# A change to a kernel

A Trainium2 kernel in raw Bass for eight cores. Each change is traced through the code before it is run; then its result is given, and at the end why.

## The inputs

From the reference program:

~~~python
kernel_name = 'mk_seq_postln_d1_jaxref_1024_0453b4'
def setup_inputs(seed: int = 0):
    np.random.seed(seed)
    _w = jnp.asarray
    def _L0_attn_setup():
        import jax, jax.numpy as jnp
        import numpy as np
        D_MODEL = 1024
        N_HEADS = 16
        D_LATENT = 256
        HEAD_DIM = D_MODEL // N_HEADS
        def apply_rope(x):
            B, T, H, D = x.shape
            inv_freq = 1.0 / 10000.0 ** (jnp.arange(0, D, 2, dtype=jnp.float32) / D)
            t = jnp.arange(T, dtype=jnp.float32)
            freqs = t[:, None] * inv_freq[None, :]
            sin_f = jnp.sin(freqs)[None, :, None, :]
            cos_f = jnp.cos(freqs)[None, :, None, :]
            x1, x2 = jnp.split(x, 2, axis=-1)
            return jnp.concatenate([x1 * cos_f - x2 * sin_f, x1 * sin_f + x2 * cos_f], axis=-1)
        key = jax.random.key(seed)
        ks = jax.random.split(key, 10)
        B, T = (4, 4096)
        s = lambda fan_in: 1.0 / np.sqrt(fan_in)
        return {'x': jax.random.normal(ks[0], (B, T, D_MODEL), dtype=jnp.float32), 'Wq': jax.random.normal(ks[1], (D_MODEL, D_MODEL), dtype=jnp.float32) * s(D_MODEL), 'bq': jnp.zeros((D_MODEL,), jnp.float32), 'Wdown': jax.random.normal(ks[2], (D_MODEL, D_LATENT), dtype=jnp.float32) * s(D_MODEL), 'bdown': jnp.zeros((D_LATENT,), jnp.float32), 'Wup': jax.random.normal(ks[3], (D_LATENT, 2 * D_MODEL), dtype=jnp.float32) * s(D_LATENT), 'bup': jnp.zeros((2 * D_MODEL,), jnp.float32), 'Wout': jax.random.normal(ks[4], (D_MODEL, D_MODEL), dtype=jnp.float32) * s(D_MODEL), 'bout': jnp.zeros((D_MODEL,), jnp.float32)}
    _L0_attn_in = _L0_attn_setup()
    def _L0_ffn_setup():
        import jax, jax.numpy as jnp
        import numpy as np
        DIM = 1024
        HIDDEN = 3072
        SCALE = 1.0 / 127.0
        def _dequant(w_int, dtype):
            return w_int.astype(dtype) * jnp.asarray(SCALE, dtype)
        key = jax.random.key(seed)
        k_x, k_g, k_u, k_d = jax.random.split(key, 4)
        x = jax.random.normal(k_x, (4, 2048, DIM), dtype=jnp.float32)
        w_gate = jax.random.randint(k_g, (HIDDEN, DIM), -127, 128, dtype=jnp.int32)
        w_up = jax.random.randint(k_u, (HIDDEN, DIM), -127, 128, dtype=jnp.int32)
        w_down = jax.random.randint(k_d, (DIM, HIDDEN), -127, 128, dtype=jnp.int32)
        return {'x': x, 'w_gate': w_gate, 'w_up': w_up, 'w_down': w_down}
    _L0_ffn_in = _L0_ffn_setup()
    _d = {
        "L0_attn_x": _L0_attn_in["x"],
        "L0_attn_Wq": _L0_attn_in["Wq"],
        "L0_attn_bq": _L0_attn_in["bq"],
        "L0_attn_Wdown": _L0_attn_in["Wdown"],
        "L0_attn_bdown": _L0_attn_in["bdown"],
        "L0_attn_Wup": _L0_attn_in["Wup"],
        "L0_attn_bup": _L0_attn_in["bup"],
        "L0_attn_Wout": _L0_attn_in["Wout"],
        "L0_attn_bout": _L0_attn_in["bout"],
        "L0_ffn_w_gate": _L0_ffn_in["w_gate"],
        "L0_ffn_w_up": _L0_ffn_in["w_up"],
        "L0_ffn_w_down": _L0_ffn_in["w_down"],
    }
    _x0 = _d["L0_attn_x"]
    _d["L0_attn_x"] = jax.random.normal(jax.random.fold_in(jax.random.key(seed), 1), (4, 8192, 1024), dtype=_x0.dtype)
    del _x0
    return _d
~~~

## The kernel

This version passes the check below. Parts that the changes do not touch are left out, as marked.

~~~python
# ... lines 1 to 4 stand in the diff
from concourse.bass_utils import run_bass_kernel_spmd
F32 = mybir.dt.float32
BF16 = mybir.dt.bfloat16
I32 = mybir.dt.int32
U16 = mybir.dt.uint16
AF = mybir.ActivationFunctionType
ALU = mybir.AluOpType
AX = mybir.AxisListType
NCORES = 8
D = 1024
NH = 16
HD = 64
DL = 256
FF = 3072
TPC = 4096
ST = 512
NST = TPC // ST
XC = D // 128
NCH = TPC // 128
MT = FF // 128
EPS = 1e-5
SCL_FF = 1.0 / (127.0 * 127.0)
EXP_SET = "natural_log_exp_and_others"
SILU_SET = "silu_and_others"
HPOS = ([16, 17, 18, 19] + [12, 13] + [20, 21, 22, 23] + [14, 15] + [8, 9, 10, 11] +
        [0, 1, 2, 3] + [4, 5, 6, 7])
HALVES = [
    ([("lat", 0, 0), ("lat", 1, 0)], [("q", 0, 0), ("v", 0, 0), ("v", 0, 1)]),
    ([("q", 1, 0), ("v", 1, 0), ("v", 1, 1)], [("q", 2, 0), ("q", 3, 0)]),
    ([("q", 4, 0), ("k", 0, 0), ("k", 1, 0)],
     [("v", 2, 0), ("q", 5, 0), ("k", 2, 0), ("v", 2, 1), ("k", 3, 0)]),
# ... lines 36 to 58 stand in the diff
    x_d = nc.dram_tensor("x", [TPC, D], F32, kind="ExternalInput")
    wq_d = nc.dram_tensor("wq", [128, 8192], F32, kind="ExternalInput")
    wdl_d = nc.dram_tensor("wdl", [128, 2048], F32, kind="ExternalInput")
    wupk_d = nc.dram_tensor("wupk", [128, 2048], F32, kind="ExternalInput")
    wupv_d = nc.dram_tensor("wupv", [128, 2048], F32, kind="ExternalInput")
    wout_d = nc.dram_tensor("wout", [128, 8192], F32, kind="ExternalInput")
    wg_d = nc.dram_tensor("wg", [128, 24576], I32, kind="ExternalInput")
    wu_d = nc.dram_tensor("wu", [128, 24576], I32, kind="ExternalInput")
    wdn_d = nc.dram_tensor("wdn", [128, 24576], I32, kind="ExternalInput")
    bias_d = nc.dram_tensor("bias", [128, 48], F32, kind="ExternalInput")
    bv_d = nc.dram_tensor("bv", [128, D], F32, kind="ExternalInput")
    bout_d = nc.dram_tensor("bout", [128, D], F32, kind="ExternalInput")
    id_d = nc.dram_tensor("idm", [128, 128], F32, kind="ExternalInput")
    y_d = nc.dram_tensor("y", [TPC, D], F32, kind="ExternalOutput")
    v_s = nc.dram_tensor("v_s", [NCH, 128, D], BF16)
    x1_s = nc.dram_tensor("x1_s", [TPC, D], BF16)
    x1t_s = nc.dram_tensor("x1t_s", [NST, 128, 4 * D], BF16)
    ctx = contextlib.ExitStack()
    E = ctx.enter_context
    with ctx:
# ... lines 79 to 84 left out
        wdl = sb("wdl", U0 + 16384, 2048, BF16)
        wupk = sb("wupk", U0 + 20480, 2048, BF16)
        wupv = sb("wupv", U0 + 24576, 2048, BF16)
        xT = [sb(f"xT{i}", U0 + 28672 + 8192 * i, 4096, BF16) for i in range(2)]
        lat = sb("lat", U0 + 45056, 1024, BF16)
# ... lines 90 to 103 left out
        V = [sb(f"V{i}", O0 + 12288 + 2048 * i, 1024, BF16) for i in range(2)]
        PT = [sb(f"PT{i}", O0 + 16384 + 4096 * i, 2048, BF16) for i in range(2)]
        avn = [sb(f"avn{i}", O0 + 24576 + 2048 * i, 1024, BF16) for i in range(2)]
        x1 = [sb(f"x1_{i}", O0 + 28672 + 2048 * i, 1024, BF16) for i in range(2)]
        x1t = [sb(f"x1t{i}", O0 + 32768 + 2048 * i, 1024, BF16) for i in range(2)]
        bout = sb("bout_sb", O0 + 36864, 1024, F32)
# ... lines 110 to 117 left out
        rc2 = sb("rc2", O0 + 47808, 32, F32)
        T0 = O0 + 51200
        st6 = [sb(f"st6_{i}", T0 + 64 * i, 12, F32) for i in range(2)]
        mv = [sb(f"mv{i}", T0 + 128 + 32 * i, 2, F32) for i in range(2)]
        rstd = [sb(f"rstd{i}", T0 + 192 + 32 * i, 1, F32) for i in range(2)]
        nmb = [sb(f"nmb{i}", T0 + 256 + 32 * i, 1, F32) for i in range(2)]
        vep = sb("vep", T0 + 320, 1, F32)
        bvt = sb("bvt", T0 + 384, 1024, F32)
        h = sb("h", O0, 12288, BF16)
        x1Tb1 = sb("x1Tb1", O0 + 24576, 4096, BF16)
        x1k = [sb(f"x1k{i}", O0 + 32768 + 2048 * i, 1024, BF16) for i in range(2)]
        r2 = [sb(f"r2_{i}", O0 + 36864 + 4096 * i, 1024, F32) for i in range(3)]
        sil = [sb(f"sil{i}", O0 + 49152 + 1024 * i, 512, BF16) for i in range(2)]
        x1Tb = [x1Tb0, x1Tb1]
        vtok = [vtok0, vtok1]
        bq, bk, bdl = bias[:, 0:16], bias[:, 16:32], bias[:, 32:34]
        par, eps, mhalf = bias[:, 34:36], bias[:, 36:37], bias[:, 37:38]
        S = E(nc.psum_tensor("S", [128, 2048], F32))
        PR = [E(nc.psum_tensor(f"PR{i}", [128, 512], F32)) for i in range(3)]
        X = E(nc.psum_tensor("X", [128, 512], F32))
# ... lines 138 to 144 stand in the diff
        d_wg = sem("d_wg")
        d_wu = [sem(f"d_wu{k}") for k in range(8)]
        d_wdn = [sem(f"d_wdn{k}") for k in range(8)]
        d_xp = [sem(f"d_xp{k}") for k in range(4)]
        d_xk = [sem(f"d_xk{i}") for i in range(3)]
        d_vs, d_v = [sem("d_vs0"), sem("d_vs1")], [sem("d_v0"), sem("d_v1")]
        d_x1, d_x1t = [sem("d_x10"), sem("d_x11")], [sem("d_x1t0"), sem("d_x1t1")]
        d_x1T, d_x1k = [sem("d_x1T0"), sem("d_x1T1")], [sem("d_x1k0"), sem("d_x1k1")]
        d_y = [sem(f"d_y{i}") for i in range(3)]
        p_pr, p_s, p_av, p_wo, p_t = (sem("p_pr"), sem("p_s"), sem("p_av"), sem("p_wo"),
                                      sem("p_t"))
        p_g, p_u, p_dn = sem("p_g"), sem("p_u"), sem("p_dn")
        a_pr, a_s, a_ex, a_av, a_t = (sem("a_pr"), sem("a_s"), sem("a_ex"), sem("a_av"),
                                      sem("a_t"))
        a_sil, a_y = sem("a_sil"), sem("a_y")
        v_z, v_odd = sem("v_z"), sem("v_odd")
        v_pr, v_cp, v_mx, v_sum, v_rc, v_pt = (
            sem("v_pr"), sem("v_cp"), sem("v_mx"), sem("v_sum"), sem("v_rc"), sem("v_pt"))
        v_wo, v_bn, v_mv = sem("v_wo"), sem("v_bn"), sem("v_mv")
        v_h, v_r2, v_bn2, v_mv2 = sem("v_h"), sem("v_r2"), sem("v_bn2"), sem("v_mv2")
        g_xb, g_sub, g_p, g_rs, g_st = (sem("g_xb"), sem("g_sub"), sem("g_p"), sem("g_rs"),
# ... lines 166 to 200 stand in the diff
                        pe.wait_ge(d_wq[a], 16)
                        x3 = x[:, :].rearrange("p (c k f t) -> p c f k t", c=8, k=4, f=2)
                        for e in range(2):
                            for c in range(8):
                                o = a * 1024 + c * 128 + e * 64
                                for hf in range(2):
                                    mm = pe.matmul(
                                        PR[n % 3][64 * hf:64 * hf + 64, 256 * e:256 * e + 256],
                                        wq[:, o:o + 64], x3[:, c, hf],
# ... lines 210 to 216 stand in the diff
                                o = a * 256 + c * 128 + e * 64
                                for hf in range(2):
                                    mm = pe.matmul(
                                        PR[n % 3][64 * hf:64 * hf + 64, 256 * e:256 * e + 256],
                                        wupk[:, o:o + 64], l3[:, c, hf],
# ... lines 222 to 237 stand in the diff
                    if c >= 3:
                        pe.wait_ge(a_av, c - 2)
                    if c >= 4:
                        pe.wait_ge(v_wo, 2 * (c - 3))
                    for g in range(8):
                        col = ck * 1024 + g * 128
                        for hf in range(2):
                            o = ((g // 4) * 2 + hf) * 512 + (g % 4) * 128
                            mm = pe.matmul(S[:, o:o + 128],
                                           Q[st % 2][64 * hf:64 * hf + 64, col:col + 128],
                                           K[st % 2][64 * hf:64 * hf + 64, col:col + 128],
                                           start=True, stop=True)
                    mm.then_inc(p_s, 1)
                def weigh_values(c):
                    pe.wait_ge(v_pt, 4 * (c + 1))
                    pe.wait_ge(d_v[c % 2], 16 * (c // 2 + 1))
# ... lines 254 to 258 left out
                    for g in range(8):
                        for hf in range(2):
                            b = ((g // 4) * 2 + hf) * 4 + g % 4
                            n = hf * 8 + g
                            mm = pe.matmul(S[64 * hf:64 * hf + 64, g * 128:(g + 1) * 128],
                                           V[c % 2][:, n * 64:(n + 1) * 64],
                                           PT[c % 2][:, b * 128:(b + 1) * 128],
                                           start=True, stop=True)
                    mm.then_inc(p_av, 1)
                def project_out(c):
# ... lines 269 to 275 left out
                    for hf in range(2):
                        for j in range(8):
                            mm = pe.matmul(S[:, 1024 + hf * 512:1536 + hf * 512],
# ... lines 279 to 281 left out
                        mm.then_inc(p_wo, 1)
                def turn(c):
# ... lines 284 to 286 left out
                    if c == 0:
                        pe.wait_ge(d_id, 16)
                    xo = X[:, :].bitcast(BF16)
                    for j in range(8):
                        mm = pe.transpose(xo[:, j * 128:(j + 1) * 128],
                                          x1[c % 2][:, j * 128:(j + 1) * 128], ident[:, :])
                    mm.then_inc(p_t, 1)
                def gate_up(n):
                    st, m = n // MT, n % MT
                    x = x1Tb[st % 2][:, :].rearrange("p (k j t) -> p k j t", k=4, j=8)
                    if m == 0:
# ... lines 298 to 305 stand in the diff
                        mm = pe.matmul(PR[2 * n % 3][:, :],
                                       wg[:, m * 1024 + j * 128:m * 1024 + (j + 1) * 128],
                                       x[:, :, j, :], start=(j == 0), stop=(j == 7))
                    mm.then_inc(p_g, 1)
                    if st == 0 and m % 3 == 0:
                        pe.wait_ge(d_wu[m // 3], 48)
                    if n >= 1:
                        pe.wait_ge(a_sil, n)
                    for j in range(8):
                        mm = pe.matmul(PR[(2 * n + 1) % 3][:, :],
                                       wu[:, m * 1024 + j * 128:m * 1024 + (j + 1) * 128],
                                       x[:, :, j, :], start=(j == 0), stop=(j == 7))
                    mm.then_inc(p_u, 1)
                KORD = list(range(9, MT)) + list(range(9))
                def down(n):
                    t, hf = n // 2 % 4, n % 2
                    if n == 0:
                        pe.wait_ge(a_av, NCH)
                        pe.wait_ge(v_wo, 2 * NCH)
                    if n >= 4:
                        pe.wait_ge(v_r2, n - 3)
                    for j, k in enumerate(KORD):
                        if n == 0 and k % 3 == 0:
                            pe.wait_ge(d_wdn[k // 3], 48)
                        if n % 8 == 0:
                            pe.wait_ge(v_h, MT * (n // 8) + max(KORD[:j + 1]) + 1)
                        o = HPOS[k] * 512 + t * 128
                        mm = pe.matmul(DB[n % 4], h[:, o:o + 128],
# ... lines 334 to 343 stand in the diff
                        weigh_values(i - 2)
                    if i >= 3:
                        project_out(i - 3)
                    for u in then:
                        project(*u)
                    if i >= 4:
                        turn(i - 4)
                weigh_values(NCH - 2)
                project_out(NCH - 3)
                gate_up(0)
                turn(NCH - 4)
# ... lines 355 to 364 left out
                for st in range(NST):
# ... lines 366 to 370 left out
            def _(act):
                def evict(n, st, kind, a, b):
                    src = PR[n % 3]
                    act.wait_ge(p_pr, n + 1)
                    if kind == "lat":
                        act.activation(lat[:, a * 512:(a + 1) * 512], src[:, :], AF.Identity,
                                       bias=bdl[:, a:a + 1]).then_inc(a_pr, 1)
                    else:
                        dst, bs = (Q, bq) if kind == "q" else (K, bk)
# ... lines 380 to 385 left out
                        op.then_inc(a_pr, 1)
# ... lines 387 to 400 left out
                def collect(c):
                    act.wait_ge(p_av, c + 1)
# ... lines 403 to 417 left out
                                   AF.Copy).then_inc(a_t, 1)
                def finish_tile(n):
                    act.wait_ge(g_st2, n + 1)
                    act.activation(r2[n % 3][:, :], r2[n % 3][:, :], AF.Identity,
                                   bias=nmb[n % 2][:, :], scale=rstd[n % 2][:, :]
                                   ).then_inc(a_y, 1)
                def silu(n):
                    act.wait_ge(p_g, n + 1)
                    if n >= 2:
                        act.wait_ge(v_h, n - 1)
                    act.activation(sil[n % 2][:, :], PR[2 * n % 3][:, :], AF.Silu,
# ... lines 429 to 440 stand in the diff
                    if i >= 5:
                        turned(i - 5)
# ... lines 443 to 449 stand in the diff
                collect(NCH - 2)
                silu(0)
                turned(NCH - 4)
                collect(NCH - 1)
                silu(1)
                turned(NCH - 3)
                silu(2)
                turned(NCH - 2)
                silu(3)
                silu(4)
                turned(NCH - 1)
                for st in range(NST):
                    for m in range(5 if st == 0 else 0, MT):
                        silu(MT * st + m)
                    for n in range(max(4 * st - 1, 0), 4 * st + 3):
                        finish_tile(n)
                finish_tile(4 * NST - 1)
            @blk.vector
            def _(ve):
                def evict(n, st, kind, a, b):
                    ve.wait_ge(p_pr, n + 1)
                    if kind == "v":
                        c = 4 * st + a
                        if c >= 2 and b == 0:
                            ve.wait_ge(d_vs[c % 2], 128 * (c // 2))
                        ve.tensor_tensor(vtok[c % 2][:, b * 512:(b + 1) * 512], PR[n % 3][:, :],
                                         bvt[:, b * 512:(b + 1) * 512], ALU.add
                                         ).then_inc(v_pr, 1)
                        return
                    dst, bs = (Q, bq) if kind == "q" else (K, bk)
                    o = dst[st % 2][:, :].rearrange("p (n g t) -> p g n t", g=16, t=2)
                    b2 = bs[:, 2 * a:2 * a + 2].unsqueeze(2).unsqueeze(3)
                    ve.tensor_tensor(o[:, 2 * a:2 * a + 2],
                                     PR[n % 3][:, :].rearrange("p (g n t) -> p g n t", g=2, t=2),
                                     b2.broadcast_to([128, 2, 128, 2]), ALU.add).then_inc(v_pr, 1)
                def pick_odd(c, b):
                    i_ = S[32 * b:32 * b + 32, :].rearrange("p (n b g t) -> p n b g t",
                                                            b=4, g=16, t=2)
                    o = Sc[c % 2][32 * b:32 * b + 32, :].rearrange("p (n g) -> p n g", g=16)
                    k = odd[32 * b:32 * b + 32, :].rearrange("p (n g) -> p n g", g=16)
# ... lines 490 to 506 left out
                def turn(c, b):
                    if b == 0:
                        ve.wait_ge(g_p, c + 1)
                        if c >= 2:
                            ve.wait_ge(p_av, c - 1)
# ... lines 512 to 529 left out
                        ve.wait_ge(v_wo, 2 * c + hf + 1)
                        ve.bn_stats(st6[0][:, 6 * hf:6 * hf + 6],
                                    x[:, hf * 512:(hf + 1) * 512]).then_inc(v_bn, 1)
                def scale_of(c):
                    ve.wait_ge(v_bn, 2 * (c + 1))
                    if c >= 2:
                        ve.wait_ge(g_st, c - 1)
                    ve.bn_aggr(mv[c % 2][:, :], st6[0][:, :].rearrange("p (a b) -> p a b", b=6)
                               ).then_inc(v_mv, 1)
                ve.memset(PT[0][:, :], 0.0).then_inc(v_z, 1)
                ve.memset(PT[1][:, :], 0.0).then_inc(v_z, 1)
                ve.wait_ge(d_c, 16)
# ... lines 542 to 551 stand in the diff
                        pick_odd(i, 0)
                    if i >= 1:
                        inverse(i - 1)
                    if i >= 0:
                        for b in range(1, 4):
                            pick_odd(i, b)
                    for u in early[:1]:
                        evict(*u)
                    if i >= 0:
                        largest(i)
                    for u in early[1:]:
                        evict(*u)
# ... lines 564 to 574 left out
                    if i % 4 == 1:
# ... lines 576 to 578 left out
                        for u in late:
                            evict(*u)
                    else:
                        for u in late[:1]:
# ... lines 583 to 585 left out
                        for u in late[1:2]:
# ... lines 587 to 589 left out
                        for u in late[2:]:
                            evict(*u)
                def hidden(n):
# ... lines 593 to 595 left out
                    if n == 0:
                        ve.wait_ge(p_av, NCH - 1)
                    elif n == 6:
                        ve.wait_ge(p_av, NCH)
                    elif n == 12:
                        ve.wait_ge(g_x1, NCH - 2)
                    elif n == 16:
                        ve.wait_ge(g_x1, NCH - 1)
                    elif n == 20:
# ... lines 605 to 608 left out
                    ve.tensor_tensor(h[:, o:o + 512], PR[(2 * n + 1) % 3][:, :], sil[n % 2][:, :],
# ... lines 610 to 619 left out
                for hf in range(2):
                    residual(NCH - 2, hf)
                spread(NCH - 2)
                scale_of(NCH - 2)
                hidden(1)
                for hf in range(2):
                    residual(NCH - 1, hf)
                spread(NCH - 1)
                scale_of(NCH - 1)
                for st in range(NST):
                    for m in range(2 if st == 0 else 0, MT):
                        hidden(MT * st + m)
                    if st == 0:
                        ve.wait_ge(g_xb, NCH)
                        ve.wait_ge(a_ex, NCH)
                        ve.wait_ge(d_vs[1], 128 * (NCH // 2))
                    for t in range(4):
                        n = 4 * st + t
                        r = r2[n % 3]
                        ve.wait_ge(d_x1k[n % 2], 16 * (n // 2 + 1))
                        if n >= 3:
                            ve.wait_ge(d_y[n % 3], 16 * (n // 3))
                        for hf in range(2):
                            ve.wait_ge(p_dn, 2 * n + hf + 1)
                            ve.scalar_tensor_tensor(
                                r[:, hf * 512:(hf + 1) * 512], DB[(2 * n + hf) % 4], SCL_FF,
                                x1k[n % 2][:, hf * 512:(hf + 1) * 512], ALU.mult,
                                ALU.add).then_inc(v_r2, 1)
                            ve.wait_ge(v_r2, 2 * n + hf + 1)
                            if n >= 1 and hf == 0:
                                ve.wait_ge(v_mv2, n)
                            ve.bn_stats(st6[1][:, 6 * hf:6 * hf + 6],
                                        r[:, hf * 512:(hf + 1) * 512]).then_inc(v_bn2, 1)
                        ve.wait_ge(v_bn2, 2 * (n + 1))
                        if n >= 2:
                            ve.wait_ge(g_st2, n - 1)
                        ve.bn_aggr(mv[n % 2][:, :], st6[1][:, :].rearrange("p (a b) -> p a b", b=6)
                                   ).then_inc(v_mv2, 1)
# ... lines 658 to 672 stand in the diff
                            sp.wait_ge(g_x1, c - 2)
                        sp.dma_start(xk[c % 3][:, :], x_d[c * 128:(c + 1) * 128, :]
                                     ).then_inc(d_xk[c % 3], 16)
                    if 0 <= i - 4 < NCH:
                        c = i - 4
                        sp.wait_ge(g_x1, c + 1)
                        sp.dma_start(x1_s[c * 128:(c + 1) * 128, :], x1[c % 2][:, :]
                                     ).then_inc(d_x1[c % 2], 16)
                    if 0 <= i - 5 < NCH:
                        c = i - 5
# ... lines 683 to 699 stand in the diff
                        sp.dma_start(x1Tb0[:, :], x1t_s[0, :, :]).then_inc(d_x1T[0], 16)
                def residual_in(n):
                    if n >= 2:
                        sp.wait_ge(v_r2, 2 * (n - 1))
                    sp.dma_start(x1k[n % 2][:, :], x1_s[n * 128:(n + 1) * 128, :]
                                 ).then_inc(d_x1k[n % 2], 16)
                def tile_out(n):
                    sp.wait_ge(a_y, n + 1)
                    sp.dma_start(y_d[n * 128:(n + 1) * 128, :], r2[n % 3][:, :]
                                 ).then_inc(d_y[n % 3], 16)
                for b in range(2):
                    sp.wait_ge(d_x1[b], 16 * (NCH // 2))
                    sp.wait_ge(d_x1t[b], 16 * (NCH // 2))
                sp.wait_ge(p_t, NCH)
                for st in range(NST):
                    if st + 1 < NST:
                        if st:
                            sp.wait_ge(p_u, MT * st)
                        sp.dma_start(x1Tb[(st + 1) % 2][:, :], x1t_s[st + 1, :, :]
                                     ).then_inc(d_x1T[(st + 1) % 2], 16)
                    residual_in(4 * st)
                    residual_in(4 * st + 1)
                    if st:
                        tile_out(4 * st - 1)
                    for t in range(3):
                        if t < 2:
                            residual_in(4 * st + t + 2)
                        tile_out(4 * st + t)
                tile_out(4 * NST - 1)
                for b in range(3):
                    sp.wait_ge(d_y[b], 16 * ((4 * NST - b + 2) // 3))
            @blk.gpsimd
# ... lines 732 to 758 stand in the diff
                gp.wait_ge(d_bo, 16)
                def add_bias(c):
                    gp.wait_ge(d_xk[c % 3], 16 * (c // 3 + 1))
                    gp.tensor_tensor(xk[c % 3][:, :], xk[c % 3][:, :], bout[:, :],
                                     ALU.add).then_inc(g_xb, 1)
                def probs(c):
                    e4 = Eb[:, :].rearrange("p (n g) -> p n g", g=16).unsqueeze(3)
                    r4 = rc2[:, :].rearrange("p (n e) -> p n e", e=2).unsqueeze(2)
                    gp.wait_ge(v_rc, c + 1)
                    gp.tensor_tensor(rc2[:, :].rearrange("p (n e) -> p n e", e=2),
                                     rc[:, :].unsqueeze(2).broadcast_to([128, 16, 2]),
                                     par.unsqueeze(1).broadcast_to([128, 16, 2]),
# ... lines 771 to 784 left out
                                     ALU.subtract).then_inc(g_sub, 1)
                def scale_of(c):
                    m = mv[c % 2]
                    gp.wait_ge(v_mv, c + 1)
                    if c >= 2:
                        gp.wait_ge(g_x1, c - 1)
                    gp.tensor_tensor(vep[:, :], m[:, 1:2], eps, ALU.add).then_inc(g_ve, 1)
                    gp.wait_ge(g_ve, c + 1)
                    gp.tensor_tensor(rstd[c % 2][:, :], vep[:, :], mhalf, ALU.pow).then_inc(g_rs, 1)
                    gp.wait_ge(g_rs, c + 1)
                    gp.tensor_scalar(nmb[c % 2][:, :], m[:, 0:1], rstd[c % 2][:, :], -1.0, ALU.mult,
                                     ALU.mult).then_inc(g_st, 1)
                def normalise(c):
                    gp.wait_ge(g_st, c + 1)
                    if c >= 2:
                        gp.wait_ge(p_t, c - 1)
                        gp.wait_ge(d_x1[c % 2], 16 * (c // 2))
                    gp.tensor_scalar(x1[c % 2][:, :], xk[c % 3][:, :], rstd[c % 2][:, :],
                                     nmb[c % 2][:, :], ALU.mult, ALU.add).then_inc(g_x1, 1)
                for i in range(NCH):
                    if i % 4 == 0 and i // 4 + 2 < NST:
                        load_x(i // 4 + 2)
                    if i >= 1:
                        probs(i - 1)
                    if i >= 4:
                        scale_of(i - 4)
                        normalise(i - 4)
                    subtract(i)
                    if i >= 2:
                        add_bias(i - 2)
                    if 2 <= i < 26:
                        m = i - 2
# ... lines 817 to 823 stand in the diff
                probs(NCH - 1)
                scale_of(NCH - 4)
                normalise(NCH - 4)
                add_bias(NCH - 2)
                load_up(4)
                add_bias(NCH - 1)
                load_up(5)
                scale_of(NCH - 3)
                normalise(NCH - 3)
                for k in range(6, 8):
                    load_up(k)
                gp.wait_ge(p_s, NCH)
# ... lines 836 to 850 left out
                for n in range(4 * NST):
# ... lines 852 to 871 left out
def kernel(L0_attn_x, L0_attn_Wq, L0_attn_bq, L0_attn_Wdown, L0_attn_bdown,
# ... lines 873 to 899 left out
    common = dict(
        wq=_lhsT_pieces(Wq), wdl=_lhsT_pieces(Wd), wupk=_lhsT_pieces(Wuk),
        wupv=_rows(Wuv), wout=_rows(Wo),
# ... lines 903 to 906 left out
        bout=np.ascontiguousarray(np.broadcast_to(bo, (128, D))),
# ... lines 908 to 910 left out
    for i in range(NCORES):
# ... lines 912 to 914 left out
        m["xt"] = np.ascontiguousarray(
            xc.reshape(NST, ST, XC, 128).transpose(0, 3, 2, 1).reshape(NST, 128, XC * ST))
        in_maps.append(m)
    nc = build_nc()
    res = run_bass_kernel_spmd(nc, in_maps, core_ids=list(range(NCORES)))
# ... lines 920 to 923 left out
~~~

## The check

Each version is built for the chip and then run in the instruction-level simulator with its race detector on. The run must end, and the outputs must be finite and agree with the reference within bounds. A version can fail by a data race, a semaphore race, a deadlock, NaN or inf, wrong values, a read of memory that it has not written, or a refusal by the build. The simulator fills memory that was never written with NaN and refuses most reads of bytes that still belong to an earlier tile.

## Change 1, to the kernel above

~~~diff
--- before.py
+++ after.py
@@ -1,4 +1,5 @@
 import contextlib
+import itertools
 import numpy as np
 import concourse.bass as bass
 import concourse.mybir as mybir
@@ -36,23 +37,48 @@
     ([("q", 6, 0), ("k", 4, 0), ("k", 5, 0)],
      [("k", 6, 0), ("q", 7, 0), ("k", 7, 0), ("v", 3, 0), ("v", 3, 1)]),
 ]
-QTR = [first + then for first, then in HALVES]
-USES = [u for quarter in QTR for u in quarter]
-NU = len(USES)
-QBASE = [sum(len(x) for x in QTR[:k]) for k in range(4)]
-def on_act(kind, a):
-    return kind == "lat" or (kind == "q" and a != 3) or (kind == "k" and a not in (3, 6))
-def on_dve(kind, a):
-    return not on_act(kind, a)
-ABEF = [sum(on_act(u[0], u[1]) for u in USES[:n]) for n in range(NU + 1)]
-VBEF = [sum(on_dve(u[0], u[1]) for u in USES[:n]) for n in range(NU + 1)]
-def a_through(n):
-    return (n // NU) * ABEF[NU] + ABEF[n % NU + 1]
-def v_through(n):
-    return (n // NU) * VBEF[NU] + VBEF[n % NU + 1]
-LAST_Q = max(n for n, u in enumerate(USES) if u[0] in "qk")
+HEADS = ([("lat", 0, 0), ("lat", 1, 0)] + [("k", a, 0) for a in range(8)] +
+         [("q", a, 0) for a in range(8)])
+VALUES = [("v", a, b) for a in range(4) for b in range(2)]
+def slots():
+    plan, n = {}, 0
+    for i in range(-1, NCH):
+        st = i // 4 + 1
+        first, then = [], []
+        if i == -1:
+            first = [(0,) + u for u in HEADS]
+        elif i == 0:
+            first = [(0,) + u for u in VALUES[:4]] + [(1,) + u for u in HALVES[0][0]]
+            then = [(1, "q", 0, 0)] + [(0,) + u for u in VALUES[4:]]
+        elif i == 1:
+            first = [(1, "q", 1, 0)] + [(1, "v", a, b) for a in range(2) for b in range(2)]
+            then = [(1,) + u for u in HALVES[1][1]]
+        elif st < NST:
+            first = [(st,) + u for u in HALVES[i % 4][0]]
+            then = [(st,) + u for u in HALVES[i % 4][1]]
+        k = len(first)
+        numbered = [(n + j,) + u for j, u in enumerate(first + then)]
+        plan[i] = numbered[:k], numbered[k:]
+        n += len(numbered)
+    return plan
+PLAN = slots()
+USES = [u for i in range(-1, NCH) for u in PLAN[i][0] + PLAN[i][1]]
+NUSE = len(USES)
+def on_act(st, kind, a):
+    if kind == "lat":
+        return True
+    if st == 0:
+        return kind != "v" and a % 2 == 0
+    return (kind == "q" and a != 3) or (kind == "k" and a not in (3, 6))
+def on_dve(st, kind, a):
+    return not on_act(st, kind, a)
+ATHRU = list(itertools.accumulate(int(on_act(*u[1:4])) for u in USES))
+VTHRU = list(itertools.accumulate(int(on_dve(*u[1:4])) for u in USES))
+XLAST = [max(u[0] for u in USES if u[1] == st and u[2] in ("lat", "q")) for st in range(NST)]
+LATENT = [max(u[0] for u in USES if u[1] == st and u[2] == "lat") for st in range(NST)]
+QKLAST = [max(u[0] for u in USES if u[1] == st and u[2] in ("q", "k")) for st in range(NST)]
 def use_no(st, kind, a, b=0):
-    return st * NU + USES.index((kind, a, b))
+    return next(u[0] for u in USES if u[1:] == (st, kind, a, b))
 def build_nc():
     nc = bass.Bass("TRN2", target_bir_lowering=False)
     xt_d = nc.dram_tensor("xt", [NST, 128, XC * ST], F32, kind="ExternalInput")
@@ -138,7 +164,8 @@
         DB = [S[:, 512 * k:512 * (k + 1)] for k in range(4)]
         def sem(name):
             return E(nc.semaphore(name))
-        d_c, d_xT, d_wdl = sem("d_c"), [sem("d_xT0"), sem("d_xT1")], sem("d_wdl")
+        d_c, d_xT = sem("d_c"), [sem("d_xT0"), sem("d_xT1")]
+        d_wdl = [sem(f"d_wdl{k}") for k in range(2)]
         d_wq = [sem(f"d_wq{m}") for m in range(8)]
         d_wk, d_wv, d_wo, d_bv, d_bo, d_id = (sem("d_wk"), sem("d_wv"), sem("d_wo"), sem("d_bv"),
                                               sem("d_bo"), sem("d_id"))
@@ -166,35 +193,21 @@
                                         sem("g_st"))
         g_x1, g_r2 = sem("g_x1"), sem("g_r2")
         g_ve, g_ve2, g_rs2, g_st2 = sem("g_ve"), sem("g_ve2"), sem("g_rs2"), sem("g_st2")
-        def quarter_of(i):
-            st = i // 4 + 1
-            if st >= NST:
-                return st, 0, []
-            return st, st * NU + QBASE[i % 4], QTR[i % 4]
-        def halves_of(i):
-            st, n0, uses = quarter_of(i)
-            numbered = [(n0 + j, st) + u for j, u in enumerate(uses)]
-            k = len(HALVES[i % 4][0])
-            return numbered[:k], numbered[k:]
         with nc.Block() as blk:
             @blk.tensor
             def _(pe):
                 def project(n, st, kind, a, b):
                     out = PR[n % 3][:, :]
                     if n >= 3:
-                        if a_through(n - 3):
-                            pe.wait_ge(a_pr, a_through(n - 3))
-                        if v_through(n - 3):
-                            pe.wait_ge(v_pr, v_through(n - 3))
+                        if ATHRU[n - 3]:
+                            pe.wait_ge(a_pr, ATHRU[n - 3])
+                        if VTHRU[n - 3]:
+                            pe.wait_ge(v_pr, VTHRU[n - 3])
                     x = xT[st % 2]
                     if kind == "lat":
                         if a == 0:
-                            if st:
-                                pe.wait_ge(d_xT[st % 2], 16 * ((st + 1) // 2))
-                            pe.wait_ge(d_wdl, 16)
+                            pe.wait_ge(d_xT[st % 2], 16 * ((st + 1) // 2))
                         for c in range(8):
-                            if st == 0 and a == 0 and c % 2 == 0:
-                                pe.wait_ge(d_xp[c // 2], 16)
                             mm = pe.matmul(out, wdl[:, a * 1024 + c * 128:a * 1024 + (c + 1) * 128],
                                            x[:, c * 512:(c + 1) * 512], start=(c == 0), stop=(c == 7))
                     elif kind == "q":
@@ -210,7 +223,7 @@
                                         start=(c == 0), stop=(c == 7))
                     elif kind == "k":
                         pe.wait_ge(d_wk, 16)
-                        pe.wait_ge(a_pr, a_through(use_no(st, "lat", 1)))
+                        pe.wait_ge(a_pr, ATHRU[LATENT[st]])
                         l3 = lat[:, :].rearrange("p (c k f t) -> p c f k t", c=2, k=4, f=2)
                         for e in range(2):
                             for c in range(2):
@@ -222,16 +235,29 @@
                                         start=(c == 0), stop=(c == 1))
                     else:
                         pe.wait_ge(d_wv, 16)
-                        pe.wait_ge(a_pr, a_through(use_no(st, "lat", 1)))
+                        pe.wait_ge(a_pr, ATHRU[LATENT[st]])
                         for c in range(2):
                             mm = pe.matmul(out, lat[:, c * 512 + a * 128:c * 512 + (a + 1) * 128],
                                            wupv[:, c * 1024 + b * 512:c * 1024 + (b + 1) * 512],
                                            start=(c == 0), stop=(c == 1))
                     mm.then_inc(p_pr, 1)
+                def first_latent():
+                    for c in range(8):
+                        if c % 2 == 0:
+                            pe.wait_ge(d_xp[c // 2], 16)
+                        for a in range(2):
+                            if c == 0:
+                                pe.wait_ge(d_wdl[a], 16)
+                            mm = pe.matmul(PR[a][:, :],
+                                           wdl[:, a * 1024 + c * 128:a * 1024 + (c + 1) * 128],
+                                           xT[0][:, c * 512:(c + 1) * 512],
+                                           start=(c == 0), stop=(c == 7))
+                            if c == 7:
+                                mm.then_inc(p_pr, 1)
                 def scores(c):
                     st, ck = c // 4, c % 4
-                    pe.wait_ge(a_pr, a_through(NU * st + LAST_Q))
-                    pe.wait_ge(v_pr, v_through(NU * st + LAST_Q))
+                    pe.wait_ge(a_pr, ATHRU[QKLAST[st]])
+                    pe.wait_ge(v_pr, VTHRU[QKLAST[st]])
                     if c >= 1:
                         pe.wait_ge(a_s, 4 * c)
                         pe.wait_ge(v_cp, 4 * c)
@@ -298,8 +324,8 @@
                         pe.wait_ge(d_x1T[st % 2], 16 * (st // 2 + 1))
                     if n == 0:
                         pe.wait_ge(d_wg, 16 * MT)
-                        pe.wait_ge(a_pr, a_through(NU * NST - 1))
-                        pe.wait_ge(v_pr, v_through(NU * NST - 1))
+                        pe.wait_ge(a_pr, ATHRU[NUSE - 1])
+                        pe.wait_ge(v_pr, VTHRU[NUSE - 1])
                     if n >= 2:
                         pe.wait_ge(v_h, n - 1)
                     for j in range(8):
@@ -334,10 +360,13 @@
                                        wdn[:, k * 1024 + hf * 512:k * 1024 + (hf + 1) * 512],
                                        start=(j == 0), stop=(j == MT - 1))
                     mm.then_inc(p_dn, 1)
-                for i in range(-4, NCH):
+                for i in range(-1, NCH):
                     if i >= 0:
                         scores(i)
-                    first, then = halves_of(i)
+                    first, then = PLAN[i]
+                    if i < 0:
+                        first_latent()
+                        first = first[2:]
                     for u in first:
                         project(*u)
                     if i >= 2:
@@ -429,12 +458,12 @@
                                    scale=1.0 / 127.0).then_inc(a_sil, 1)
                 act.preload_act_table_set(EXP_SET)
                 act.wait_ge(d_c, 16)
-                for i in range(-4, NCH):
-                    first, then = halves_of(i)
+                for i in range(-1, NCH):
+                    first, then = PLAN[i]
                     if i >= 0:
                         pick_even(i)
                     for u in first:
-                        if on_act(u[2], u[3]):
+                        if on_act(*u[1:4]):
                             evict(*u)
                     if i >= 2:
                         collect(i - 2)
@@ -443,7 +472,7 @@
                     if i >= 0:
                         exps(i)
                     for u in then:
-                        if on_act(u[2], u[3]):
+                        if on_act(*u[1:4]):
                             evict(*u)
                 act.preload_act_table_set(SILU_SET)
                 turned(NCH - 5)
@@ -542,10 +571,10 @@
                 ve.tensor_copy(odd[:, :], par[:, 1:2].broadcast_to([128, 256])).then_inc(v_odd, 1)
                 ve.wait_ge(d_bv, 16)
                 ve.wait_ge(v_odd, 1)
-                for i in range(-4, NCH):
-                    first, then = halves_of(i)
-                    early = [u for u in first if on_dve(u[2], u[3])]
-                    late = [u for u in then if on_dve(u[2], u[3])]
+                for i in range(-1, NCH):
+                    first, then = PLAN[i]
+                    early = [u for u in first if on_dve(*u[1:4])]
+                    late = [u for u in then if on_dve(*u[1:4])]
                     if i >= 1:
                         total(i - 1)
                     if i >= 0:
@@ -658,15 +687,29 @@
             @blk.sync
             def _(sp):
                 sp.dma_start(bias[:, :], bias_d[:, :]).then_inc(d_c, 16)
+                def values_out(i):
+                    for n, st, kind, a, b in (PLAN[i][0] + PLAN[i][1] if i < NCH else []):
+                        if kind == "v" and b == 1:
+                            c = 4 * st + a
+                            sp.wait_ge(v_pr, VTHRU[n])
+                            rows = v_s[c, :, :].rearrange("(b g t) (n d) -> b t n g d",
+                                                          b=4, t=2, d=64)
+                            for b in range(4):
+                                for t in range(2):
+                                    sp.dma_start(rows[b, t], vtok[c % 2][2 * b + t:128:8, :].rearrange(
+                                        "p (g d) -> p g d", d=64)).then_inc(d_vs[c % 2], 16)
+                def values_in(c):
+                    sp.wait_ge(d_vs[c % 2], 128 * (c // 2 + 1))
+                    if c >= 2:
+                        sp.wait_ge(p_av, c - 1)
+                    sp.dma_start(V[c % 2][:, :], v_s[c, :, :]).then_inc(d_v[c % 2], 16)
+                sp.wait_ge(d_xp[3], 16)
                 sp.dma_start(bvt[:, :], bv_d[:, :]).then_inc(d_bv, 16)
-                for i in range(-4, NCH + 5):
-                    if i == 0:
-                        sp.dma_start(bout[:, :], bout_d[:, :]).then_inc(d_bo, 16)
-                    if 0 <= i < NCH:
-                        sp.wait_ge(d_vs[i % 2], 128 * (i // 2 + 1))
-                        if i >= 2:
-                            sp.wait_ge(p_av, i - 1)
-                        sp.dma_start(V[i % 2][:, :], v_s[i, :, :]).then_inc(d_v[i % 2], 16)
+                sp.dma_start(bout[:, :], bout_d[:, :]).then_inc(d_bo, 16)
+                values_out(0)
+                for i in range(NCH + 5):
+                    if i < NCH:
+                        values_in(i)
                     if 0 <= i - 1 < NCH:
                         c = i - 1
                         if c >= 3:
@@ -683,17 +726,8 @@
                         sp.wait_ge(a_t, c + 1)
                         sp.dma_start(x1t_s[c // 4, :, (c % 4) * 1024:(c % 4 + 1) * 1024],
                                      x1t[c % 2][:, :]).then_inc(d_x1t[c % 2], 16)
-                    st, n0, uses = quarter_of(i)
-                    for j, (kind, a, b) in enumerate(uses):
-                        if kind == "v" and b == 1:
-                            c = 4 * st + a
-                            sp.wait_ge(v_pr, v_through(n0 + j))
-                            rows = v_s[c, :, :].rearrange("(b g t) (n d) -> b t n g d",
-                                                          b=4, t=2, d=64)
-                            for b in range(4):
-                                for t in range(2):
-                                    sp.dma_start(rows[b, t], vtok[c % 2][2 * b + t:128:8, :].rearrange(
-                                        "p (g d) -> p g d", d=64)).then_inc(d_vs[c % 2], 16)
+                    if i:
+                        values_out(i)
                     if i == 12:
                         for b in range(2):
                             sp.wait_ge(d_x1t[b], 32)
@@ -732,27 +766,26 @@
             def _(gp):
                 def load_x(st):
                     if st >= 2:
-                        gp.wait_ge(p_pr, NU * (st - 1))
+                        gp.wait_ge(p_pr, XLAST[st - 2] + 1)
                     gp.dma_start(xT[st % 2][:, :], xt_d[st, :, :]).then_inc(d_xT[st % 2], 16)
                 def load_up(k):
                     for m in range(3 * k, 3 * k + 3):
                         gp.dma_start(wu[:, m * 1024:(m + 1) * 1024],
                                      wu_d[:, m * 1024:(m + 1) * 1024]).then_inc(d_wu[k], 16)
-                gp.dma_start(wdl[:, :], wdl_d[:, :]).then_inc(d_wdl, 16)
-                for k in range(4):
+                gp.dma_start(wdl[:, 0:1024], wdl_d[:, 0:1024]).then_inc(d_wdl[0], 16)
+                gp.dma_start(xT[0][:, 0:1024], xt_d[0, :, 0:1024]).then_inc(d_xp[0], 16)
+                gp.dma_start(wdl[:, 1024:2048], wdl_d[:, 1024:2048]).then_inc(d_wdl[1], 16)
+                for k in range(1, 4):
                     gp.dma_start(xT[0][:, k * 1024:(k + 1) * 1024],
                                  xt_d[0, :, k * 1024:(k + 1) * 1024]).then_inc(d_xp[k], 16)
+                gp.dma_start(wupk[:, :], wupk_d[:, :]).then_inc(d_wk, 16)
                 for m in range(8):
                     gp.dma_start(wq[:, m * 1024:(m + 1) * 1024], wq_d[:, m * 1024:(m + 1) * 1024]
                                  ).then_inc(d_wq[m], 16)
-                    if m == 1:
-                        gp.dma_start(wupk[:, :], wupk_d[:, :]).then_inc(d_wk, 16)
-                    if m == 3:
-                        gp.dma_start(wupv[:, :], wupv_d[:, :]).then_inc(d_wv, 16)
+                gp.dma_start(wupv[:, :], wupv_d[:, :]).then_inc(d_wv, 16)
+                load_x(1)
                 gp.dma_start(ident[:, :], id_d[:, :]).then_inc(d_id, 16)
-                gp.wait_ge(p_pr, QBASE[2])
-                load_x(1)
-                gp.wait_ge(d_vs[1], 256)
+                gp.wait_ge(d_vs[1], 128)
                 for k in range(2):
                     gp.dma_start(wout[:, k * 4096:(k + 1) * 4096],
                                  wout_d[:, k * 4096:(k + 1) * 4096]).then_inc(d_wo, 16)
@@ -817,7 +850,7 @@
                         gp.dma_start(wg[:, m * 1024:(m + 1) * 1024],
                                      wg_d[:, m * 1024:(m + 1) * 1024]).then_inc(d_wg, 16)
                     if i == NCH - 4:
-                        gp.wait_ge(p_pr, NU * NST)
+                        gp.wait_ge(p_pr, NUSE)
                         gp.wait_ge(d_vs[0], 128 * (NCH // 2))
                     if i >= NCH - 4:
                         load_up(i - NCH + 4)
~~~

### Trace

1. Hunks in order.
- `itertools` import.
- `PLAN`, `USES`, `ATHRU`, `VTHRU`, `XLAST`, `LATENT`, `QKLAST` replace the quarter tables; use number n picks `PR[n % 3]`.
- `d_wdl` becomes two semaphores.
- PE: `project` waits renamed; new `first_latent` (`PR[0]`, `PR[1]`, `d_xp`, `d_wdl`); `scores`, `gate_up` renamed; loop from -1.
- ACT, DVE: loops from -1, `on_act(st, kind, a)`.
- SP: `values_out`, `values_in`, `values_out(0)` hoisted (`vtok`, `v_s`, `V`, `d_vs`, `d_v`).
- GpSimd: `load_x` wait, load order, `p_pr` wait before `load_x(1)` removed, `d_vs[1]` 256 becomes 128, `NUSE`.

2. Numbering. i=-1: n0,1 lat; n2..9 k; n10..17 q. i=0 first: n18..21 v(0,0),(0,1),(1,0),(1,1); n22,23 lat of st 1. Then: n24 q0 of st 1; n25..28 v(2,0),(2,1),(3,0),(3,1). i=1 first: n29 q1, n30..33 v of chunks 4, 5. Then: n34,35 q2,q3. i=2: n36..43; i=3: n44..51. Each st has 26 uses; `NUSE` = 208. `XLAST` = 17, 49; `LATENT` = 1, 23; `QKLAST` = 17, 49. ACT takes n0,1 and even a: `ATHRU[17]`=10, `VTHRU[17]`=8, `VTHRU[19]`=10, `VTHRU[21]`=12, `VTHRU[26]`=14, `VTHRU[28]`=16.

3. `first_latent`. Two groups interleave, in `PR[0]` and `PR[1]`. Do the start flags clear each other? Each tensor is 512 fp32, one bank, and the Trainium skill, PSUM — Partial Sum Buffer, says a first matmul clears only its own bank. `d_xp[c // 2]` covers columns c*512, and `d_wdl[a]` covers `a * 1024` onward; each semaphore has one DMA. At c=7 a=0 gives `p_pr`=1 and a=1 gives 2, matching `evict`'s `n + 1`. Use n2 writes `PR[2]` after `ATHRU[1]`=2. Closed.

4. `xT`. `load_x(1)` is the first write of `xT[1]`; n22 waits `d_xT[1]` ≥ 16. `load_x(2)` waits `p_pr` ≥ 18, the last q of st 0, and increments `d_xT[0]` to 16; lat of st 2 waits 16*(3//2)=16. `load_x(3)` waits `p_pr` ≥ 50 at i=4 and st 3 waits 32. The counts agree. `xT` sits at U0+28672, past `wupv`, so the removed wait guarded no printed alias.

5. `lat` overwrite. ACT evicts n22 into `lat[:, 0:512]` after `p_pr` ≥ 23 and n23 into `lat[:, 512:1024]` after `p_pr` ≥ 24. ACT's `evict` for lat prints only `act.wait_ge(p_pr, n + 1)`. Who still reads the latent of st 0? `PLAN[0][1]` holds `(0,) + u for u in VALUES[4:]`: n25..28, which read `lat[:, c * 512 + a * 128 ...]` with a=2,3. `lat` is one buffer of 1024 columns, not indexed by st.

6. What those reads wait on. `pe.wait_ge(a_pr, ATHRU[LATENT[st]])` with st=0 is `a_pr` ≥ 2, long met. The slot wait: n25 waits `ATHRU[22]`=11, so the eviction of n22 has completed and columns 0:512 hold st 1. But n25 also reads c=1, `lat[:, 768:896]`, while ACT's eviction of n23 (count 12) is not waited on until n26 (`ATHRU[23]`=12). n24 waits `ATHRU[21]`=10 only. ACT's write starts after `p_pr` ≥ 24, which precedes n25, so neither side orders the other. The read by n25 and the write by evict n23 are unordered. `weigh_values` (`i >= 2`) and `project_out` (`i >= 3`) do not run at i=0, so neither adds a wait between them on PE. This is a data race on `lat`, and n26..28 read st 1's latent on every schedule: values for chunks 2 and 3 are wrong.

7. Does the run reach n25? PE at i=0: `scores(0)` waits `a_pr` ≥ 10, `v_pr` ≥ 8. DVE first needs `d_c`, `d_bv`; SP issues `bvt` after `d_xp[3]`, which GpSimd issues without waits. n18 needs `d_wv`, issued before any GpSimd wait. DVE evicts n18 after `pick_odd(0, ·)`, then `largest(0)`, then n19..21; chunks 0 and 1 need no `d_vs` wait. n22 needs `VTHRU[19]`, n23 `VTHRU[20]`, n24 `VTHRU[21]`. ACT: `pick_even(0)`, evict n22, n23, `exps(0)`, evict n24. n25 needs only the eviction of n22. Lines 387 to 400, 490 to 506 and 564 to 574 are left out, so the waits of `pick_even` and `largest` are unseen; the printed waits all resolve, and n25 is issued.

8. `vtok` and deadlock at i=0. SP `values_out(0)`: chunk 0 waits `v_pr` ≥ 10, eight DMAs, `d_vs[0]`=128; chunk 1 waits 12, `d_vs[1]`=128; chunk 2 waits 14; chunk 3 waits 16. DVE evict n25 (c=2, b=0) waits `d_vs[0]` ≥ 128, met; n27 waits `d_vs[1]` ≥ 128. GpSimd stops at `d_vs[1]` ≥ 128 before `subtract(0)`; that needs only n21, evicted early, so `exps(0)`, evict n24 and n27 can follow.

9. Semaphore counts on `d_vs`. `values_in(0)` comes after `values_out(0)` and waits `d_vs[0]` ≥ 128, when chunk 2's DMAs are already issued on the same semaphore. Could chunk 2's increments fill the count? Chunk 2's DMAs follow `v_pr` ≥ 14, which follows DVE's own wait on `d_vs[0]` ≥ 128, so 128 was reached by chunk 0 alone. For GpSimd's `d_vs[1]` ≥ 128, chunk 3's DMAs follow DVE's wait on the same value at n27. Both waits are unambiguous. What `wout` overlaps is declared in lines left out, so the weakened 256 to 128 cannot be judged.

10. i=1. `values_in(0)`, then `values_in(1)`, the `xk` load of chunk 0, then `values_out(1)`: chunk 4 at n31, chunk 5 at n33. DVE evict n30 waits `d_vs[0]` ≥ 256, issued in `values_out(0)`; n32 waits `d_vs[1]` ≥ 256. `values_in(2)` waits `d_vs[0]` ≥ 256 and `p_av` ≥ 1, from `weigh_values(0)` at i=2, which needs `d_v[0]` ≥ 16, already issued. No cycle in the printed lines.

11. Tail. `gate_up(0)` waits `ATHRU[207]`, `VTHRU[207]`; GpSimd waits `p_pr` ≥ 208. For i ≥ 28, st=8 gives empty plans, and `values_out` guards `i < NCH`. Chunk totals stay 16 per parity, 128*16 on each `d_vs`. Consistent.

12. Weighing. Two faults come from one place: st 1's latent is evicted into the single `lat` buffer before n25..28 read st 0's. The wrong values for chunks 2 and 3 are certain but are seen only at the final comparison. The unordered pair, ACT's write of `lat[:, 512:1024]` for n23 against PE's read of `lat[:, 768:896]` in n25, has no semaphore edge on any schedule and arises at i=0. The forecast is that the race detector reports it first; wrong values are the fallback.

Verdict before the run: it fails with a data race (chance of passing: 2 in 100).

### Result

The version failed with a data race.

~~~text
RaceCondition: Single-core race (core 0)
READ(lat_50) without proper synchronization with prior op WRITE(lat_50) which is Activation instruction #24, but this READ is only synchronized with Activation instructions through #23.
Prior Instruction I-11265 : ACT Activation out=[dt.bfloat16@lat_50_set+512:[[1024, 128], [1, 512]]] in=[dt.float32@PR2_set:[[512, 128], [1, 512]], dt.float32@bias_sb_60_set+33:[[48, 128], [1, 1]], 1, 0] func=ActivationFunctionType.Identity  update:S[a_pr]++1
Current Instruction I-605 :  PE Matmult out=[dt.float32@PR1_set:[[512, 128], [1, 512]]] in=[dt.bfloat16@wupv_47_set+1024:[[2048, 128], [1, 512]], dt.bfloat16@lat_50_set+768:[[1024, 128], [1, 128]]] start_tensor_calc=False stop_tensor_calc=True tile_size=(128, 128) tile_position=(0, 0)  update:S[p_pr]++1
~~~

## Trying a fix

Step 6 found it: `lat_50_set+512` from `PR2_set` is n23's eviction, `lat_50_set+768` into `PR1_set` is n25's read. #24 and #23 count Activation instructions. The repair must place all readers of stage 0 before stage 1's latents; `PLAN[0]` sets that order for every engine.

~~~diff
--- before.py
+++ after.py
@@ -49,6 +49,7 @@
             first = [(0,) + u for u in HEADS]
         elif i == 0:
-            first = [(0,) + u for u in VALUES[:4]] + [(1,) + u for u in HALVES[0][0]]
-            then = [(1, "q", 0, 0)] + [(0,) + u for u in VALUES[4:]]
+            first = [(0,) + u for u in VALUES[:4]]
+            then = ([(0,) + u for u in VALUES[4:]] + [(1,) + u for u in HALVES[0][0]] +
+                    [(1, "q", 0, 0)])
         elif i == 1:
             first = [(1, "q", 1, 0)] + [(1, "v", a, b) for a in range(2) for b in range(2)]
~~~

The values become n22..25, the latents n26 and n27, and q0 n28. ACT's `p_pr` waits of 27 and 28 now follow every stage 0 read of `lat`. The tables recount themselves, and later numbers stay. ACT evicts the latents after `exps(0)`, whose inputs need only n21 and earlier. The remaining risk lies in left-out waits and in what `wout` overlaps behind the weakened `d_vs[1]` wait. Chance of passing: 87 in 100.

The patched version passed the check.

The pass confirms that numbering all stage 0 values before stage 1's latents clears the race, with nothing hidden behind it in the check; the patched version was not run on a chip. It is a cure. The try's "must" is too strict: a second `lat` buffer for alternate stages would separate the two as well, where there is room for it. The patch gives up evicting those latents before `exps(0)` and projecting q0 before the last four values. That `exps(0)` needs only n21 and earlier was a guess at left-out lines. No other printed place needs mending.

## Why change 1 failed

The rule comes from the code: a write guarded only by `act.wait_ge(p_pr, n + 1)` is safe once every earlier reader has a lower use number. The kernel before the change kept that order, with `("v", 3, 1)` last in each stage. Change 1 broke it by numbering stage 1's latents 22 and 23, ahead of stage 0's last values, 25 to 28.

The Trainium skill, PSUM — Partial Sum Buffer, states that matmuls complete in program order. A chip would be harmed too: chunks 2 and 3 would get wrong values (not run).

The trace in hindsight. Steps 5 and 6 decided it.

Step 2 is false in "`XLAST` = 17, 49". Use 48 is q7 and use 49 is k7, so `XLAST[1]` = 48. Step 4 inherits this: "`load_x(3)` waits `p_pr` ≥ 50" should be 49. Neither bears on the fault.

Step 7 rested partly on left-out waits; the message confirms that use 25 is reached. Step 9's doubt about `wout` rested on left-out declarations. The patched version keeps the wait of 128 and passed, so no fault from it showed in the check; whether `wout` overlaps anything stays unseen. The wrong values named in steps 6 and 12 were never seen in a run, since the race was reported first.

To carry over. When a projection schedule is reordered across stages, list each buffer not indexed by stage whose write waits only on its own use count, such as `lat`, and check that every reader of one stage is numbered before the next stage's write; otherwise give the stages separate buffers, for example.
